# A change to a kernel

A Trainium2 kernel in raw Bass. Each change is traced through the code before it is run; then its result is given, and at the end why.

## The inputs

From the reference program:

~~~python
kernel_name = 'mk_macaron_d1_jaxref_r8_4bf8b1'
~~~

The reference program's inputs, by name, type and shape:

~~~text
L0_attn_x: float32 [4, 512, 256]
L0_attn_Wq: float32 [256, 256]
L0_attn_bq: float32 [256]
L0_attn_Wk: float32 [256, 256]
L0_attn_bk: float32 [256]
L0_attn_Wv: float32 [256, 256]
L0_attn_bv: float32 [256]
L0_attn_Wo: float32 [256, 256]
L0_attn_bo: float32 [256]
L0_ffn_Wg: float32 [8, 256, 256]
L0_ffn_Wu: float32 [8, 256, 256]
L0_ffn_Wd: float32 [8, 256, 256]
L0_ffn_Wr: float32 [256, 8]
L0_ffn_temperature: float32 [1]
~~~

## The kernel

This version passes the check below. Parts that the changes do not touch are left out, as marked.

~~~python
import concourse.bass as bass
from concourse import mybir
from contextlib import ExitStack
F32 = mybir.dt.float32
F32R = mybir.dt.float32r
BF16 = mybir.dt.bfloat16
I32 = mybir.dt.int32
ALU = mybir.AluOpType
ACT = mybir.ActivationFunctionType
AX = mybir.AxisListType
P = 128
BATCH, T, D = 4, 512, 256
E, F = 8, 256
H = 16
HD = D // H
KT = D // P
FT = F // P
NT = BATCH * T // P
QT = T // P
EPS = 1e-5
GOLD = 0.36787944117144233
LOWER = 0.21231792754821915
UPPER = 0.5
MASKED = -1.0e30
RSQRT_SEED = float(0x5F3759DF)
CB = E * FT
NBLOCK = 2 * BATCH
NCH = NBLOCK * CB
LAG = 2
NG, NA = 3, 3
NHID, NHT = 3, 2
NWB, NWD, NSTAGE, NST = 2, 2, 3, 3
GH = 4
GR = H // GH
HT = T // 2
HM = P // HD
Q_PARTS = (0, 0, 0, 1, 1, 2)
K_PARTS = (0, 1, 2, 0, 1, 0)
KROWS = len(Q_PARTS) * HD
SROWS = KROWS + 2
LAYOUT = [[(0, 0, 0)], [(1, 0, 0)], [(0, 1, 0), (0, 3, 384)], [(1, 1, 0), (1, 3, 384)],
          [(0, 2, 0), (1, 2, 256)]]
WHERE = {(h, j): (k, c) for k, row in enumerate(LAYOUT) for h, j, c in row}
PB = len(LAYOUT)
GB = 2 * PB
MASKS = 3
CONSTS = 9
ROUTE_PIECES = 5
RSTD_PIECES = 4
def f32(ap):
    return ap.bitcast(F32)
class Chain:
    def __init__(self, eng, sem):
        self.eng, self.sem, self.count = eng, sem, 0
    def __call__(self, ins):
        self.count += 1
        ins.then_inc(self.sem, 1)
        self.eng.wait_ge(self.sem, self.count)
M0, PERIOD = 27.1, 4.55
def schedule():
    at = []
    def put(t, *items):
        at.extend((t, it) for it in items)
    for n in range(NCH):
        put(n, ("g", n, 0))
        put(n + 0.17, ("g", n, 1))
        put(n + 0.18, ("t", n))
        put(n + 0.34, ("u", n, 0))
        put(n + 0.50, ("u", n, 1))
        put(n + 0.51, ("h", n))
        for i in range(QT):
            put(n + LAG + 0.66 + 0.08 * i, ("d", n, i))
        put(n + 0.85, ("hi", n))
        put(n + 1.5, ("lo", n))
    for q in range(NBLOCK):
        put(CB * (q + 1) + LAG - 1 + 0.95, ("add", q))
    for e in range(E):
        put(2 * e - 7.5 if e else -20, ("ld", e))
        put(2 * e - 3.0 if e else -8.6, ("sg", e))
        put(2 * e + 0.05 if e >= NWD else 2 * e - 2.02, ("sd", e))
        put(2 * e + 0.2, ("wds", e))
    for k in range(2):
        put(2 * (E + k) - 5.5, ("la", k))
        put(2 * (E + k) - 1.0, ("sa", k))
    for b, t in enumerate((-21, -6.0, -1.0, 3.0)):
        put(t, ("ldx", b))
    wt_at = {0: 1.0}
    put(-9.4, ("small",))
    put(-9.3, ("ln", 0, 0), ("ln", 0, 1))
    put(-9.2, ("xt", 0, 0), ("xt", 0, 1))
    put(-8.3, ("z", 0))
    put(1.0, ("wt", 0))
    for k in range(RSTD_PIECES):
        put(-9.5, ("rstd", 0, k))
    for k in range(ROUTE_PIECES):
        put(-7.9 + 0.1 * k, ("route", 0, k))
    for q in range(1, NBLOCK):
        start = CB * (q - 1) + {4: 2.2, 6: 6.8, 7: 8.2}.get(q, 5.0)
        for k in range(RSTD_PIECES):
            put(start + 0.25 * k, ("rstd", q, k))
        put(start + 1.2, ("ln", q, 0))
        put(start + 1.4, ("ln", q, 1))
        put(start + 2.0, ("xt", q, 0))
        put(start + 2.4, ("xt", q, 1))
        put(start + 3.0, ("z", q))
        for k in range(ROUTE_PIECES):
            put(start + 3.75 + 0.35 * k, ("route", q, k))
        wt_at[q] = start + 5.8
        put(wt_at[q], ("wt", q))
    for m in range(NBLOCK * E):
        put(max(2 * m - 1.7, wt_at[m // E] + 0.35), ("wb", m))
        if m >= E:
            put(2 * m + 0.1, ("wdl", m))
    for b in range(BATCH):
        meet = [M0 + PERIOD * (b * GR + g) for g in range(GR + 1)]
        head = meet[0] - (9.8 if b else 7.65)
        for k in range(RSTD_PIECES):
            put(head - 1.4 + 0.25 * k, ("arstd", b, k))
        put(head - 0.4, ("aln", b, 0))
        put(head - 0.2, ("aln", b, 1))
        for f in range(2):
            put(head + 2.3 * f, ("x", b, f))
            for u in range(4):
                put(head + 2.3 * f + 0.5 + 0.4 * u, ("qk", b, f, u))
                put(head + 2.3 * f + 0.7 + 0.4 * u, ("ql", b, f, u))
        for f in range(2):
            put(meet[0] + 1.0 + 0.5 * f if b else head + 4.4 + 0.5 * f, ("v", b, f))
        for g in range(GR):
            loads = (head + 3.9, head + 4.0, head + 4.7, meet[2] - 1.5)
            put(max(loads[g], meet[g - 1] - 1.5 if g else 0), ("st", b, g))
            for k in range(GH * QT):
                put(meet[g] - PERIOD + 0.15 + 0.27 * k if b + g else meet[0] - 2.1 + 0.115 * k, ("max", b, g, k))
            put(meet[g], ("mt", b, g))
            put(meet[g] + 0.35, ("mx", b, g))
            for r in range(GB):
                put(meet[g] + 1.1 + 0.33 * r, ("exp", b, g, r))
            put(meet[g + 1] + 0.45, ("pv", b, g))
            put(meet[g + 1] + 1.3, ("t1", b, g))
        for p in range(2):
            put(meet[GR] + 2.4 + 0.2 * p, ("t2", b, p))
            put(meet[GR] + 3.0 + 0.5 * p, ("wo", b, p))
    assert len({it for _, it in at}) == len(at)
    return spaced({it: t for t, it in at})
def spaced(t):
    follower = {"qk": "ql", "mt": "mx"}
    moved = True
    while moved:
        moved = False
        uses = sorted((it for it in t if it[0] in RING), key=lambda it: t[it])
        for before, it in zip(uses, uses[NA:]):
            left = t[before] + DELAY[LAST[before[0]]][before[0]] + 0.01
            if t[it] < left:
                if it[0] in follower:
                    t[(follower[it[0]],) + it[1:]] += left - t[it]
                t[it] = left
                moved = True
                break
    return [(x, it) for it, x in t.items()]
DELAY = {
    "act": {"t": 0.19, "hi": 0.34, "xt": 0.12, "x": 0.12, "route": -0.25, "wt": 0.08, "qk": 0.14, "ql": 0.16, "v": 0.45,
            "max": 0.0, "mt": 0.08, "exp": 0.06, "pv": 0.48, "t2": 0.12},
    "dve": {"t": 0.32, "h": 0.19, "add": 0.07, "xt": 0.25, "x": 0.25, "z": 0.38, "qk": 0.26, "ql": 0.26, "max": 0.05,
            "mt": 0.2, "t1": 0.12, "t2": 0.24, "wo": 0.4},
    "pool": {"exp": 0.2},
    "sp": {"wt": 0.2, "ql": 0.4, "add": 0.3},
}
def order_of(at, engine):
    late = DELAY.get(engine, {})
    return [it for _, it in sorted(((t + late.get(it[0], 0.0), it) for t, it in at), key=lambda x: x[0])]
LAST = {k: "act" for k in ("wt", "v", "exp", "pv")} | {
    k: "dve" for k in ("xt", "x", "z", "qk", "max", "mt", "t1", "t2", "wo")}
RING = ("xt", "z", "wt", "x", "qk", "v", "max", "mt", "exp", "pv", "t1", "t2", "wo")
def build(nc, A, out):
    with ExitStack() as ctx:
        def sb(name, shape, dt=F32):
            return ctx.enter_context(nc.sbuf_tensor(name, shape, dt))
        def sem(name):
            return ctx.enter_context(nc.semaphore(name))
        def bank(name):
            return ctx.enter_context(nc.psum_tensor(name, [P, 512], F32))
        def dram(name, shape, dt):
            return nc.dram_tensor(name, shape, dt, kind="Internal").ap()
        at = schedule()
        PE_ORDER, ACT_ORDER, DVE_ORDER, POOL_ORDER, SP_ORDER = (
            order_of(at, e) for e in ("pe", "act", "dve", "pool", "sp"))
        USE = {it: k for k, it in enumerate(it for it in PE_ORDER if it[0] in RING)}
        XN_BEFORE, latest = {}, {}
        for it in ACT_ORDER:
            if it[0] in ("ln", "aln"):
                if it[2] in latest:
                    XN_BEFORE[it] = latest[it[2]]
                latest[it[2]] = ("xt" if it[0] == "ln" else "x",) + it[1:]
        x_res = sb("x_res", [P, NT, D])
        wgu_hi = sb("wgu_hi", [P, E, KT, 2 * F], F32R)
        wgu_lo = sb("wgu_lo", [P, E, KT, 2 * F], F32R)
        wd = [sb(f"wd{i}", [P, FT, 2 * D], F32R) for i in range(NWD)]
        wa = sb("wa", [P, 4, KT, 2 * D], F32R)
        wr = sb("wr", [P, KT, 2 * E], F32R)
        temp = sb("temp", [P, 1])
        half_rt = sb("half_rt", [P, 1])
        bq = sb("bq", [P, KT])
        bk = sb("bk", [P, KT])
        rows = sb("rows", [2, 2, D], F32R)
        ones = sb("ones", [2, P], F32R)
        sel = sb("sel", [2, 1])
        ident = sb("ident", [P, P])
        rev = sb("rev", [P, QT, E])
        mask = sb("mask", [P, T], BF16)
        stats = sb("stats", [P, NT, 6])
        mv = sb("mv", [P, NT, 2])
        var = sb("var", [P, NT])
        rstd = sb("rstd", [P, NT])
# ... lines 213 to 220 left out
        wb = [sb(f"wb{i}", [P, T]) for i in range(NWB)]
        wt = sb("wt", [QT * E, P])
        z = sb("z", [P, QT, E])
        th = sb("th", [P, QT, E])
# ... lines 225 to 250 left out
        def over(name, shape, dt, at):
            return nc.alloc_sbuf_tensor_at(name, shape, dt, offset=at)
# ... lines 253 to 281 left out
        gu_full = sem("gu_full")
        gu_free = sem("gu_free")
        tanh_done = sem("tanh_done")
        hw_done = sem("hw_done")
        hi_done = sem("hi_done")
        lo_done = sem("lo_done")
# ... lines 288 to 314 left out
        def full(it):
            return USE[it] + 1
        def rbank(it):
            return ra[USE[it] % NA]
        def emptied(it):
            return ra_free[USE[it] % NA], USE[it] // NA + 1
        def loads_of(n, ring, first):
            return sum(1 for k in range(first, n + 1) if k % ring == n % ring)
        with nc.Block() as block:
            @block.tensor
            def _(pe):
                mm = nc.tensor.matmul
                def transpose(o, in_):
                    return nc.tensor.transpose(o, in_, ident[:, :])
                pe.wait_ge(consts, 2)
                for it in PE_ORDER:
# ... lines 331 to 335 left out
                    if kind in ("g", "u"):
# ... lines 337 to 339 left out
                        if c == 0:
                            if n % CB == 0 and not s:
                                pe.wait_ge(*emptied(("xt", q, 0)))
                                pe.wait_ge(*emptied(("xt", q, 1)))
                            if q == 0 and f == 0 and not s:
                                pe.wait_ge(g_lo, e + 1)
                            if k >= NG:
                                pe.wait_ge(gu_free, k - NG + 1)
                        b_, col = gu[k % NG][:, :], s * F + f * P
                        w_hi, w_lo = wgu_hi[:, e, c, col:col + P], wgu_lo[:, e, c, col:col + P]
# ... lines 350 to 354 left out
                    if kind == "d":
# ... lines 356 to 371 left out
                        if i == QT - 1:
                            last.then_inc(down_done, 1)
                    if kind in ("xt", "x"):
                        m = it[2]
                        if kind == "xt":
                            pe.wait_ge(ln_done, 2 * (2 * it[1] + m + 1))
                        else:
# ... lines 379 to 384 left out
                    if kind == "z":
                        q = it[1]
                        pe.wait_ge(*emptied(("xt", q, 0)))
                        pe.wait_ge(*emptied(("xt", q, 1)))
                        pe.wait_ge(r_lo, 1)
                        for i in range(QT):
# ... lines 391 to 394 left out
                        last.then_inc(ra_full, 1)
                    if kind == "wt":
                        pe.wait_ge(wts_done, it[1] + 1)
                        transpose(o[0:QT * E, 0:P], wts[:, :, :].rearrange("p e i -> p (e i)")).then_inc(ra_full, 1)
                    if kind == "qk":
                        b, f, u = it[1:]
                        m, w, tok = u // 2, u % 2, slice(f * HT, (f + 1) * HT)
# ... lines 402 to 410 left out
                    if kind in ("v", "wo"):
                        w = 2 if kind == "v" else 3
                        hi, lo = (x2_hi, x2_lo) if kind == "v" else (ct_hi[it[2]], ct_lo[it[2]])
                        if kind == "wo":
                            pe.wait_ge(*emptied(("t2",) + it[1:]))
                        pe.wait_ge(rows_done, 2)
                        for i in range(2):
# ... lines 418 to 420 left out
                            for c in range(KT):
                                w_hi, w_lo = wa[:, w, c, 0:D], wa[:, w, c, D:2 * D]
                                mm(b_, hi[:, c, tok], w_hi, start=False, stop=False)
                                mm(b_, hi[:, c, tok], w_lo, start=False, stop=False)
                                last = mm(b_, lo[:, c, tok], w_hi, start=False, stop=c == KT - 1)
                        last.then_inc(ra_full, 1)
                    if kind == "max":
                        b, g, s = it[1:]
                        G, hh, i = b * GR + g, s // QT, s % QT
# ... lines 430 to 433 left out
                    if kind == "mt":
                        G = it[1] * GR + it[2]
                        pe.wait_ge(*emptied(("max", it[1], it[2], GH * QT - 1)))
                        transpose(o[0:GH * QT, 0:P], mx[G % 2][:, :]).then_inc(ra_full, 1)
                    if kind == "exp":
                        b, g, r = it[1:]
                        G, pr = b * GR + g, r // PB
# ... lines 441 to 449 left out
                    if kind == "pv":
                        b, g = it[1:]
                        G = b * GR + g
# ... lines 453 to 475 left out
            def _(act):
# ... lines 477 to 481 left out
                def normalise(dst, t):
                    return nc.scalar.activation(dst, x_res[:, t, :], ACT.Identity, scale=rstd[:, t:t + 1],
                                                bias=shift[:, t:t + 1])
                for it in ACT_ORDER:
                    kind = it[0]
                    if kind in RING:
                        o, freed = rbank(it), ra_free[USE[it] % NA]
                    if kind in ("xt", "wt", "x", "qk", "v", "mt", "exp", "pv", "t2"):
                        act.wait_ge(ra_full, full(it))
                    if kind == "small":
# ... lines 492 to 506 left out
                        nc.scalar.activation(wd[e % NWD][:, :, 0:D], stage[e % NSTAGE][:, :, 2 * F:2 * F + D],
                                             ACT.Copy).then_inc(d_hi, 1)
                    if kind == "sa":
                        k = it[1]
                        i = (E + k) % NSTAGE
                        act.wait_ge(stage_in[i], 48 * ((E + k) // NSTAGE) + 32)
                        for w in range(2):
                            ins = nc.scalar.activation(wa[:, 2 * k + w, :, 0:D], stage[i][:, :, w * D:(w + 1) * D],
                                                       ACT.Copy)
                        ins.then_inc(a_hi, 1)
                    if kind in ("ln", "aln"):
                        b, m = it[1] % BATCH, it[2]
                        if kind == "ln":
                            act.wait_ge(st_done, it[1] + 1)
                        else:
                            act.wait_ge(ast_done, b + 1)
                        if it in XN_BEFORE:
                            act.wait_ge(ra_full, full(XN_BEFORE[it]))
                        for i in range(2):
                            ins = normalise(xn[m][:, i, :], b * QT + 2 * m + i)
                            ins.then_inc(ln_done if kind == "ln" else aln_done, 1)
                    if kind == "xt":
                        q, m = it[1:]
                        nc.scalar.activation(xt_hi[q % 2][:, :, m * HT:(m + 1) * HT],
                                             o[:, :].rearrange("p (c t) -> p c t", c=KT),
                                             ACT.Copy).then_inc(xhi_done, 1)
                    if kind == "route" and it[2] == 0:
                        act.wait_ge(*emptied(("z", it[1])))
                        act.wait_ge(rows_done, 2)
                        nc.scalar.activation(th[:, :, :], z[:, :, :], ACT.Tanh, scale=half_rt[:, 0:1]).then_inc(th_done, 1)
                    if kind == "route" and it[2] == 1:
                        act.wait_ge(nd_done, it[1] + 1)
                        nc.scalar.activation(near[:, 0, :, :], ndist[:, :, :], ACT.Exp, scale=1.0 / 0.1)
                        nc.scalar.activation(near[:, 1, :, :], ndist[:, :, :], ACT.Exp, scale=1.0 / 0.3).then_inc(te_done, 1)
                    if kind == "wt":
                        q = it[1]
                        if q > 0:
                            act.wait_ge(w_st, 16 * q)
                        nc.scalar.activation(wt[:, :], o[0:QT * E, 0:P], ACT.Copy).then_inc(freed, 1)
                    if kind == "t":
                        n = it[1]
                        act.wait_ge(gu_full, 2 * n + 1)
                        if n >= NHID:
                            act.wait_ge(lo_done, n - NHID + 1)
                        nc.scalar.activation(hid[n % NHID][:, :], gu[2 * n % NG][:, :], ACT.Tanh,
                                             scale=0.5).then_inc(tanh_done, 1)
                    if kind == "hi":
                        n = it[1]
                        act.wait_ge(hw_done, n + 1)
                        if n >= NHT:
                            act.wait_ge(down_done, n - NHT + 1)
                        nc.scalar.activation(ht_hi[n % NHT][:, :], hid[n % NHID][:, :], ACT.Copy).then_inc(hi_done, 1)
                    if kind == "x":
                        b, f = it[1:]
                        if f == 0 and b > 1:
                            act.wait_ge(ra_full, full(("wo", b - 2, 1)))
                        nc.scalar.activation(x2_hi[:, :, f * HT:(f + 1) * HT], o[:, :].rearrange("p (c t) -> p c t", c=KT),
                                             ACT.Copy).then_inc(x2hi_done, 1)
                    if kind == "qk":
                        b, f, u = it[1:]
                        k, bias = b * 8 + f * 4 + u, (bq, bk)[u % 2]
                        if k >= 2:
                            act.wait_ge(qk_st[k % 2], 16 * (k // 2))
                        nc.scalar.activation(parts[k % 2][:, 0, :], o[:, 0:HT], ACT.Identity,
                                             bias=bias[:, u // 2:u // 2 + 1]).then_inc(qk_h, 1)
                    if kind == "ql":
                        b, f, u = it[1:]
                        k = b * 8 + f * 4 + u
                        act.wait_ge(*emptied(("qk", b, f, u)))
                        nc.scalar.activation(parts[k % 2][:, 1, :], rest[:, :], ACT.Copy).then_inc(qk_m, 1)
                    if kind == "v":
                        b, f = it[1:]
                        act.wait_ge(consts, 8)
                        if b > 0:
                            act.wait_ge(ra_full, full(("pv", b - 1, GR - 1)))
                        ins = nc.scalar.activation(vf[:, 2 * f:2 * f + 2, :, 0:HD],
                                                   o[:, :].rearrange("p (i h c) -> p i h c", i=2, c=HD), ACT.Copy)
                        ins.then_inc(freed, 1)
                    if kind == "mt":
                        G = it[1] * GR + it[2]
                        if G > 0:
                            act.wait_ge(mx_ld[(G - 1) % NST], 32 * ((G - 1) // NST + 1))
                        nc.scalar.activation(mp[:, 0, :], o[0:GH * QT, 0:P], ACT.Copy).then_inc(mh_done, 1)
                    if kind == "mx":
                        G = it[1] * GR + it[2]
                        act.wait_ge(*emptied(("mt",) + it[1:]))
                        if G >= NST:
                            act.wait_ge(ra_full, full(("exp", (G - NST) // GR, (G - NST) % GR, GB - 1)))
                        for c in range(2):
                            act.dma_start(q_st[KROWS + c:KROWS + c + 1, G % NST, :, :].rearrange("a h t -> a (h t)"),
                                          mp[:, c, :]).then_inc(mx_ld[G % NST], 16)
                    if kind == "exp":
                        b, g, r = it[1:]
                        if r == 0 and b + g > 0:
                            prev = ("pv", b, g - 1) if g else ("pv", b - 1, GR - 1)
                            act.wait_ge(ra_full, full(prev))
                        nc.scalar.activation(probs[:, r // PB, r % PB, :], o[:, :], ACT.Exp,
# ... lines 604 to 616 left out
            def _(dve):
                link = Chain(dve, own)
                a3 = (slice(None),) * 3
                def wide(ap):
                    return ap.unsqueeze(2).to_broadcast([P, QT, E])
                def rstd_piece(b, k):
# ... lines 623 to 632 left out
                    if k == 2:
                        link(nc.vector.tensor_scalar(v, mv[:, tile, 1], EPS, None, ALU.add))
                        link(nc.vector.tensor_scalar(y.bitcast(I32), v.bitcast(I32), -0.5, RSQRT_SEED, ALU.mult, ALU.add))
                    for _ in range((0, 0, 1, 2)[k]):
                        link(nc.vector.tensor_tensor(tmp, y, v, ALU.mult))
                        link(nc.vector.scalar_tensor_tensor(out=tmp, in0=tmp, scalar=-0.5, in1=y, op0=ALU.mult,
                                                            op1=ALU.mult))
                        link(nc.vector.scalar_tensor_tensor(out=y, in0=tmp, scalar=1.5, in1=y, op0=ALU.add,
                                                            op1=ALU.mult))
                    if k == 3:
                        return nc.vector.scalar_tensor_tensor(out=shift[:, tile], in0=mv[:, tile, 0], scalar=-1.0, in1=y,
                                                              op0=ALU.mult, op1=ALU.mult)
                def best(vals):
                    link(nc.vector.tensor_reduce(out=top[:, :], in_=vals, axis=AX.X, op=ALU.max))
                    link(nc.vector.tensor_tensor(eq[a3], vals, wide(top[:, :]), ALU.is_equal))
                    link(nc.vector.tensor_tensor(eq[a3], eq[a3], rev[a3], ALU.mult))
                    link(nc.vector.tensor_reduce(out=top[:, :], in_=eq[a3], axis=AX.X, op=ALU.max))
                def route_piece(q, k):
                    if k == 0:
                        dve.wait_ge(th_done, q + 1)
                        nc.vector.tensor_scalar(inh[a3], th[a3], 0.5, 0.5 - GOLD, ALU.mult, ALU.add)
                        link(nc.vector.tensor_scalar(zone[a3], th[a3], 2.0 * UPPER - 1.0, None, ALU.is_le))
                        nc.vector.scalar_tensor_tensor(out=ndist[a3], in0=inh[a3], scalar=-1.0, in1=inh[a3],
# ... lines 656 to 658 left out
                    if k == 1:
                        best(ndist[a3])
                        link(nc.vector.tensor_tensor(pick[a3], rev[a3], wide(top[:, :]), ALU.is_equal))
                        link(nc.vector.scalar_tensor_tensor(out=second[a3], in0=pick[a3], scalar=MASKED, in1=ndist[a3],
                                                            op0=ALU.mult, op1=ALU.add))
                    if k == 2:
                        best(second[a3])
                        link(nc.vector.tensor_tensor(eq[a3], rev[a3], wide(top[:, :]), ALU.is_equal))
                        link(nc.vector.tensor_tensor(pick[a3], pick[a3], eq[a3], ALU.add))
                    if k == 3:
                        dve.wait_ge(te_done, q + 1)
                        nc.vector.tensor_tensor(near[:, 0, :, :], near[:, 0, :, :], zone[a3], ALU.mult)
                        link(nc.vector.tensor_tensor(near[:, 1, :, :], near[:, 1, :, :], pick[a3], ALU.mult))
                        link(nc.vector.tensor_reduce(out=sums[:, 0:2, :], in_=near[:, :, :, :], axis=AX.X, op=ALU.add))
                        link(nc.vector.tensor_scalar(sums[:, 2, :], sums[:, 0, :], 1e-8, None, ALU.is_lt))
                    if k == 4:
                        nc.vector.tensor_tensor(pick[a3], near[:, 1, :, :], wide(sums[:, 2, :]), ALU.mult)
                        link(nc.vector.tensor_tensor(sums[:, 3, :], sums[:, 1, :], sums[:, 2, :], ALU.mult))
                        nc.vector.tensor_tensor(zone[a3], near[:, 0, :, :], pick[a3], ALU.add)
                        link(nc.vector.tensor_tensor(sums[:, 3, :], sums[:, 3, :], sums[:, 0, :], ALU.add))
                        link(nc.vector.tensor_scalar(sums[:, 3, :], sums[:, 3, :], 1e-8, None, ALU.max))
                        link(nc.vector.reciprocal(sums[:, 3, :], sums[:, 3, :]))
                        if q > 0:
                            dve.wait_ge(ra_full, full(("wt", q - 1)))
                        nc.vector.scalar_tensor_tensor(out=wts[:, :, :].rearrange("p e i -> p i e"), in0=zone[a3],
                                                       scalar=0.25, in1=wide(sums[:, 3, :]), op0=ALU.mult,
                                                       op1=ALU.mult).then_inc(wts_done, 1)
                for it in DVE_ORDER:
# ... lines 687 to 689 left out
                    if kind == "small":
# ... lines 691 to 695 left out
                        link(nc.vector.scalar_tensor_tensor(out=rows[:, :, :], in0=f32(rows_hi[:, :, :]), scalar=sel[:, 0:1],
                                                            in1=rows_in[:, :, :], op0=ALU.mult, op1=ALU.add))
                        link(nc.vector.reciprocal(half_rt[:, :], temp[:, :]))
                        nc.vector.tensor_scalar(half_rt[:, :], half_rt[:, :], 0.5, None, ALU.mult).then_inc(rows_done, 1)
# ... lines 700 to 704 left out
                    if kind == "sd":
                        e = it[1]
                        dve.wait_ge(d_hi, e + 1)
                        nc.vector.tensor_tensor(wd[e % NWD][:, :, D:2 * D], stage[e % NSTAGE][:, :, 2 * F:2 * F + D],
                                                f32(wd[e % NWD][:, :, 0:D]), ALU.subtract).then_inc(d_lo, 1)
                    if kind == "sa":
                        k = it[1]
                        i = (E + k) % NSTAGE
                        dve.wait_ge(a_hi, k + 1)
                        for w in range(2):
                            ins = nc.vector.tensor_tensor(wa[:, 2 * k + w, :, D:2 * D], stage[i][:, :, w * D:(w + 1) * D],
                                                          f32(wa[:, 2 * k + w, :, 0:D]), ALU.subtract)
                        ins.then_inc(a_lo, 1)
                    if kind in ("rstd", "arstd"):
                        q, k = it[1:]
                        b = q % BATCH
                        if k == 0 and kind == "rstd" and q < BATCH:
                            dve.wait_ge(x_in[b], 16)
                        if k == 0 and kind == "rstd" and q >= BATCH:
                            dve.wait_ge(*emptied(("wo", b, 0)))
                            dve.wait_ge(*emptied(("wo", b, 1)))
                        if k == 0 and kind == "arstd":
                            dve.wait_ge(x_done, 2 * b + 2)
                        ins = rstd_piece(b, k)
                        if ins is not None:
                            ins.then_inc(st_done if kind == "rstd" else ast_done, 1)
                    if kind == "xt":
                        q, m = it[1:]
                        half = slice(m * HT, (m + 1) * HT)
                        dve.wait_ge(xhi_done, 2 * q + m + 1)
                        nc.vector.tensor_tensor(xt_lo[q % 2][:, :, half], o[:, :].rearrange("p (c t) -> p c t", c=KT),
                                                f32(xt_hi[q % 2][:, :, half]), ALU.subtract).then_inc(freed, 1)
                    if kind == "z":
                        dve.wait_ge(ra_full, full(it))
                        nc.vector.tensor_reduce(out=z[a3], in_=o[:, 0:QT * 2 * E].rearrange("p (i s e) -> p i e s", i=QT, s=2),
                                                axis=AX.X, op=ALU.add).then_inc(freed, 1)
                    if kind == "route":
                        route_piece(*it[1:])
                    if kind == "t":
                        n = it[1]
                        tb = hid[n % NHID][:, :]
                        dve.wait_ge(tanh_done, n + 1)
                        nc.vector.scalar_tensor_tensor(out=tb, in0=tb, scalar=1.0, in1=gu[2 * n % NG][:, :], op0=ALU.add,
                                                       op1=ALU.mult).then_inc(gu_free, 1)
                    if kind == "h":
                        n = it[1]
                        tb = hid[n % NHID][:, :]
                        dve.wait_ge(gu_full, 2 * n + 2)
                        dve.wait_ge(gu_free, 2 * n + 1)
                        nc.vector.tensor_tensor(tb, tb, gu[(2 * n + 1) % NG][:, :], ALU.mult).then_inc(gu_free, 1)
                    if kind == "lo":
                        n = it[1]
                        dve.wait_ge(hi_done, n + 1)
                        nc.vector.tensor_tensor(ht_lo[n % NHT][:, :], hid[n % NHID][:, :], f32(ht_hi[n % NHT][:, :]),
                                                ALU.subtract).then_inc(lo_done, 1)
                    if kind == "add":
                        q = it[1]
                        b = q % BATCH
                        dve.wait_ge(down_done, CB * (q + 1))
                        for m in range(2):
                            xt = x_res[:, b * QT + 2 * m:b * QT + 2 * m + 2, :].rearrange("p i d -> p (i d)")
                            nc.vector.tensor_tensor(xt, dn[m][:, :], xt, ALU.add).then_inc(x_done, 1)
                    if kind == "x":
                        b, f = it[1:]
                        dve.wait_ge(x2hi_done, 2 * b + f + 1)
                        half = slice(f * HT, (f + 1) * HT)
                        nc.vector.tensor_tensor(x2_lo[:, :, half], o[:, :].rearrange("p (c t) -> p c t", c=KT),
                                                f32(x2_hi[:, :, half]), ALU.subtract).then_inc(freed, 1)
                    if kind == "qk":
                        b, f, u = it[1:]
                        k, bias = b * 8 + f * 4 + u, (bq, bk)[u % 2]
                        dve.wait_ge(qk_h, k + 1)
                        if k > 0:
                            dve.wait_ge(qk_l, k)
                        nc.vector.scalar_tensor_tensor(out=rest[:, :], in0=o[:, 0:HT], scalar=bias[:, u // 2:u // 2 + 1],
                                                       in1=parts[k % 2][:, 0, :], op0=ALU.add,
                                                       op1=ALU.subtract).then_inc(freed, 1)
                    if kind == "ql":
                        b, f, u = it[1:]
                        k = b * 8 + f * 4 + u
                        dve.wait_ge(qk_m, k + 1)
                        nc.vector.tensor_tensor(parts[k % 2][:, 2, :], rest[:, :], parts[k % 2][:, 1, :],
                                                ALU.subtract).then_inc(qk_l, 1)
                    if kind == "max":
                        b, g, s = it[1:]
                        w = (s % QT + 1) * P
                        if b + g + s == 0:
                            dve.wait_ge(consts, 7)
                        dve.wait_ge(ra_full, full(it))
                        nc.vector.tensor_tensor_reduce(out=junk[:, USE[it] % NA, 0:w], in0=o[:, 0:w], in1=mask[:, T - w:T], scale=1.0,
                                                       scalar=-3.0e38, op0=ALU.add, op1=ALU.max,
                                                       accum_out=mx[(b * GR + g) % 2][:, s:s + 1]).then_inc(freed, 1)
                    if kind == "mt":
                        dve.wait_ge(mh_done, it[1] * GR + it[2] + 1)
                        nc.vector.tensor_tensor(mp[:, 1, :], o[0:GH * QT, 0:P], mp[:, 0, :], ALU.subtract).then_inc(freed, 1)
                    if kind == "t1":
                        b, g = it[1:]
                        heads = o[:, :].rearrange("p (n c) -> p n c", c=2 * HD)
                        dve.wait_ge(ra_full, full(it))
                        link(nc.vector.reciprocal(rec[:, :], heads[:, :, HD]))
                        nc.vector.tensor_tensor(
                            cn[:, :, g * GH * HD:(g + 1) * GH * HD].rearrange("p i (h f) -> p i h f", f=HD),
                            o[:, :].rearrange("p (i h c) -> p i h c", i=QT, c=2 * HD)[:, :, :, 0:HD],
                            rec[:, :].rearrange("p (i h) -> p i h", i=QT).unsqueeze(3).to_broadcast([P, QT, GH, HD]),
                            ALU.mult).then_inc(freed, 1)
                    if kind == "t2":
                        dve.wait_ge(chi_done, 2 * it[1] + it[2] + 1)
                        nc.vector.tensor_tensor(ct_lo[it[2]][:, :, :], o[:, :].rearrange("p (c t) -> p c t", c=KT),
                                                f32(ct_hi[it[2]][:, :, :]), ALU.subtract).then_inc(freed, 1)
                    if kind == "wo":
                        b, p = it[1:]
                        xt = x_res[:, b * QT + 2 * p:b * QT + 2 * p + 2, :].rearrange("p i d -> p (i d)")
                        dve.wait_ge(ra_full, full(it))
                        nc.vector.tensor_tensor(xt, o[:, :], xt, ALU.add).then_inc(freed, 1)
            @block.gpsimd
            def _(pool):
                chain = Chain(pool, consts)
                chain(nc.gpsimd.memset(ident[:, :], 0.0))
                chain(nc.gpsimd.affine_select(out=ident[:, :], in_=ident[:, :], compare_op=ALU.not_equal, fill=1.0, base=0,
                                              pattern=[[-1, P]], channel_multiplier=1))
                chain(nc.gpsimd.memset(ones_f[:, :], 1.0))
                chain(nc.gpsimd.iota(sel[:, :], pattern=[[0, 1]], base=0, channel_multiplier=-1,
                                     allow_small_or_imprecise_dtypes=True))
                chain(nc.gpsimd.iota(rev[:, :, :], pattern=[[0, QT], [-1, E]], base=E, channel_multiplier=0,
                                     allow_small_or_imprecise_dtypes=True))
                chain(nc.gpsimd.memset(mask[:, :], 0.0))
                chain(nc.gpsimd.affine_select(out=mask[:, T - P:T], in_=mask[:, T - P:T], compare_op=ALU.is_ge, fill=MASKED,
                                              base=0, pattern=[[-1, P]], channel_multiplier=1))
                chain(nc.gpsimd.memset(vf[:, :, :, HD:2 * HD], 1.0))
                chain(nc.gpsimd.memset(k_st[KROWS:SROWS, :, :, :], -1.0))
                assert chain.count == CONSTS
                def keep_causal(view, n):
                    nc.gpsimd.affine_select(out=view, in_=view, compare_op=ALU.is_ge, fill=0.0, base=0,
                                            pattern=[[0, n], [1, P]], channel_multiplier=-1).then_inc(mk_done, 1)
                for it in POOL_ORDER:
                    kind = it[0]
                    if kind == "hi":
                        n = it[1]
                        m = n // FT
                        tb = hid[n % NHID][:, :]
                        pool.wait_ge(gu_free, 2 * n + 2)
                        pool.wait_ge(wb_ld[m % NWB], 16 * (m // NWB + 1))
                        nc.gpsimd.tensor_tensor(tb, tb, wb[m % NWB][:, :], ALU.mult).then_inc(hw_done, 1)
                    if kind == "exp" and it[3] % PB == PB - 1:
                        pr = it[3] // PB
                        pool.wait_ge(*emptied(it))
                        keep_causal(probs[:, pr, :, 0:P], 5)
                        keep_causal(probs[:, pr, 2:4, 3 * P:4 * P], 2)
                        keep_causal(probs[:, pr, 4:5, 2 * P:3 * P], 1)
            @block.sync
            def _(sp):
                for it in SP_ORDER:
                    kind = it[0]
                    if kind == "ldx":
                        b = it[1]
                        sp.dma_start(x_res[:, b * QT:(b + 1) * QT, :],
                                     A["x"][b].rearrange("(i p) d -> p i d", p=P)).then_inc(x_in[b], 16)
                    if kind == "ld":
                        e = it[1]
                        i = e % NSTAGE
                        if e >= NSTAGE:
                            sp.wait_ge(g_lo, e - NSTAGE + 1)
                            sp.wait_ge(d_lo, e - NSTAGE + 1)
                        for w, name in enumerate(("Wg", "Wu", "Wd")):
                            sp.dma_start(stage[i][:, :, w * D:(w + 1) * D],
                                         A[name][e].rearrange("(k p) f -> p k f", p=P)).then_inc(stage_in[i], 16)
                    if kind == "la":
                        k = it[1]
                        i = (E + k) % NSTAGE
                        sp.wait_ge(g_lo, E + k - NSTAGE + 1)
                        sp.wait_ge(d_lo, E + k - NSTAGE + 1)
                        for w in range(2):
                            sp.dma_start(stage[i][:, :, w * D:(w + 1) * D],
                                         A[("WqT", "WkT", "WvT", "WoT")[2 * k + w]].rearrange("(k p) o -> p k o", p=P)
                                         ).then_inc(stage_in[i], 16)
                    if kind == "wds":
                        e = it[1]
                        sp.wait_ge(d_lo, e + 1)
                        sp.dma_start(wd_dram[e], f32(wd[e % NWD][:, :, :]).rearrange("p f d -> p (f d)")
                                     ).then_inc(wd_st[e % NWD], 16)
                    if kind == "wdl":
                        m = it[1]
                        e = m % E
                        sp.wait_ge(wd_st[e % NWD], 16 * (e // NWD + 1))
                        if m - NWD < E:
                            sp.wait_ge(wd_st[(m - NWD) % NWD], 16 * ((m - NWD) // NWD + 1))
                        sp.wait_ge(down_done, FT * (m - NWD + 1))
                        sp.dma_start(f32(wd[m % NWD][:, :, :]).rearrange("p f d -> p (f d)"), wd_dram[e]
                                     ).then_inc(wd_ld[m % NWD], 16)
                    if kind == "wt":
                        q = it[1]
                        sp.wait_ge(*emptied(it))
                        sp.dma_start(wts_dram[q].rearrange("e i t -> (e i) t"), wt[:, :]).then_inc(w_st, 16)
                    if kind == "wb":
                        m = it[1]
                        sp.wait_ge(w_st, 16 * (m // E + 1))
                        if m >= NWB:
                            sp.wait_ge(hw_done, FT * (m - NWB + 1))
                        src = wts_dram[m // E, m % E].rearrange("i t -> (i t)").unsqueeze(0).to_broadcast([P, T])
                        sp.dma_start(wb[m % NWB][:, :], src).then_inc(wb_ld[m % NWB], 16)
                    if kind == "ql":
                        b, f, u = it[1:]
                        k = b * 8 + f * 4 + u
# ... lines 908 to 910 left out
                    if kind == "st":
# ... lines 912 to 915 left out
                        if G >= NST:
                            sp.wait_ge(ra_full, full(("exp", (G - NST) // GR, (G - NST) % GR, GB - 1)))
                        heads = slice(g % 2 * GH * HD, (g % 2 + 1) * GH * HD)
                        for w, (stack, parts_of) in enumerate(((q_st, Q_PARTS), (k_st, K_PARTS))):
                            for j, part in enumerate(parts_of):
                                sp.dma_start(stack[j * HD:(j + 1) * HD, G % NST, :, :],
                                             qk_dram[b, 2 * m + w, part][heads, :].rearrange("(h f) t -> f h t", f=HD)
                                             ).then_inc(st_ld[G % NST], 16)
                    if kind == "add" and it[1] >= BATCH:
                        q = it[1]
                        b = q % BATCH
# ... lines 927 to 930 left out
def kernel(**inputs):
# ... lines 932 to 934 left out
    def raw(name):
        return np.asarray(inputs["L0_" + name])
    def row(name):
        return np.ascontiguousarray(np.broadcast_to(raw(name)[None, :], (P, raw(name).shape[0])))
# ... lines 939 to 954 left out
    A = {n: nc.dram_tensor("in_" + n, a.shape, mybir.dt.from_np(a.dtype), kind="ExternalInput").ap()
         for n, a in arrays.items()}
    out = nc.dram_tensor("out_x", (BATCH * T, D), F32, kind="ExternalOutput").ap()
# ... lines 958 to 961 left out
~~~

## The check

Each version is built for the chip and then run in the instruction-level simulator with its race detector on. The run must end, and the outputs must be finite and agree with the reference within bounds. A version can fail by a data race, a semaphore race, a deadlock, NaN or inf, wrong values, a read of memory that it has not written, or a refusal by the build. The simulator fills memory that was never written with NaN and refuses most reads of bytes that still belong to an earlier tile. The race detector takes semaphore waits and drains, with what follows from them, as order. Queue order serves between TensorE's matmuls and transposes, except in the row-tile case below; on another engine it does not order a compute instruction's write after an earlier compute instruction's read, whatever the distance. It also counts as data races, when nothing orders them, two engines on one PSUM bank and 32-partition quadrant, reads included; two matmuls from different row tiles of one tiling mode into one bank and quadrant; and two Pool instructions in which different Q7 cores both read or both write the same 16 partitions, the cores being counted from each operand's start partition. A wait on an engine's compute instruction covers its earlier compute instructions. Most reads of SBUF or PSUM bytes last written under another tensor's name are refused, padding included.

## Change 1, to the kernel above

~~~diff
--- before.py
+++ after.py
@@ -71,7 +71,7 @@
         for i in range(QT):
             put(n + LAG + 0.66 + 0.08 * i, ("d", n, i))
         put(n + 0.85, ("hi", n))
-        put(n + 1.5, ("lo", n))
+        put(n + 1.3, ("lo", n))
     for q in range(NBLOCK):
         put(CB * (q + 1) + LAG - 1 + 0.95, ("add", q))
     for e in range(E):
@@ -157,11 +157,11 @@
                 break
     return [(x, it) for it, x in t.items()]
 DELAY = {
-    "act": {"t": 0.19, "hi": 0.34, "xt": 0.12, "x": 0.12, "route": -0.25, "wt": 0.08, "qk": 0.14, "ql": 0.16, "v": 0.45,
+    "act": {"t": 0.19, "hi": 0.16, "xt": 0.12, "x": 0.12, "route": -0.25, "wt": 0.08, "qk": 0.14, "ql": 0.16, "v": 0.45,
             "max": 0.0, "mt": 0.08, "exp": 0.06, "pv": 0.48, "t2": 0.12},
-    "dve": {"t": 0.32, "h": 0.19, "add": 0.07, "xt": 0.25, "x": 0.25, "z": 0.38, "qk": 0.26, "ql": 0.26, "max": 0.05,
+    "dve": {"t": 0.32, "h": 0.32, "add": 0.07, "xt": 0.25, "x": 0.25, "z": 0.38, "qk": 0.26, "ql": 0.26, "max": 0.05,
             "mt": 0.2, "t1": 0.12, "t2": 0.24, "wo": 0.4},
-    "pool": {"exp": 0.2},
+    "pool": {"exp": 0.2, "hi": -0.33},
     "sp": {"wt": 0.2, "ql": 0.4, "add": 0.3},
 }
 def order_of(at, engine):
@@ -552,7 +552,7 @@
                                              scale=0.5).then_inc(tanh_done, 1)
                     if kind == "hi":
                         n = it[1]
-                        act.wait_ge(hw_done, n + 1)
+                        act.wait_ge(gu_free, 2 * n + 2)
                         if n >= NHT:
                             act.wait_ge(down_done, n - NHT + 1)
                         nc.scalar.activation(ht_hi[n % NHT][:, :], hid[n % NHID][:, :], ACT.Copy).then_inc(hi_done, 1)
@@ -750,7 +750,7 @@
                         n = it[1]
                         tb = hid[n % NHID][:, :]
                         dve.wait_ge(gu_full, 2 * n + 2)
-                        dve.wait_ge(gu_free, 2 * n + 1)
+                        dve.wait_ge(hw_done, n + 1)
                         nc.vector.tensor_tensor(tb, tb, gu[(2 * n + 1) % NG][:, :], ALU.mult).then_inc(gu_free, 1)
                     if kind == "lo":
                         n = it[1]
@@ -842,7 +842,7 @@
                         n = it[1]
                         m = n // FT
                         tb = hid[n % NHID][:, :]
-                        pool.wait_ge(gu_free, 2 * n + 2)
+                        pool.wait_ge(gu_free, 2 * n + 1)
                         pool.wait_ge(wb_ld[m % NWB], 16 * (m // NWB + 1))
                         nc.gpsimd.tensor_tensor(tb, tb, wb[m % NWB][:, :], ALU.mult).then_inc(hw_done, 1)
                     if kind == "exp" and it[3] % PB == PB - 1:
~~~

### Trace

1. The diff, hunk by hunk.
 - `lo` nominal time goes from n+1.5 to n+1.3: DVE order; `ht_lo`, `hid`, `lo_done`.
 - `DELAY["act"]["hi"]` goes from 0.34 to 0.16: position of the `ht_hi` copy in the ACT order.
 - `DELAY["dve"]["h"]` goes from 0.19 to 0.32: position of the up-multiply in the DVE order.
 - `DELAY["pool"]["hi"] = -0.33` is new: position of the `wb` multiply in the Pool order.
 - ACT `hi` waits on `gu_free` 2n+2 instead of `hw_done` n+1.
 - DVE `h` waits on `hw_done` n+1 instead of `gu_free` 2n+1.
 - Pool `hi` waits on `gu_free` 2n+1 instead of 2n+2.
 No buffer, bank, shape or operand changes.

2. The new chain on `hid[n % NHID]`. ACT `t` writes tanh, then `tanh_done`. DVE `t` does (tanh+1)*gate, then `gu_free`. Pool multiplies by `wb`, then `hw_done`. DVE `h` multiplies by up, then `gu_free`. ACT `hi` copies to `ht_hi`, then `hi_done`. DVE `lo` subtracts, then `lo_done`. The arithmetic is the same product with two factors swapped, so values move only by fp32 rounding.

3. Does `gu_free` still count in the order t(n), h(n), t(n+1)? The DVE times are t(n) = n+0.18+0.32 = n+0.50, h(n) = n+0.51+0.32 = n+0.83, t(n+1) = n+1.50. For n=0 these are 0.50, 0.83, 1.50; for n=64 they are 64.50, 64.83, 65.50; the last pair, n=127, gives 127.50, 127.83. The counts 2n+1 and 2n+2 therefore still name t(n) and h(n). All increments come from DVE, so the semaphore itself is sound.

4. Is the same-buffer ordering kept? DVE `h` lost its own-engine wait on `gu_free` 2n+1. Pool performs `pool.wait_ge(gu_free, 2 * n + 1)` before its multiply, and DVE `h` waits `hw_done` n+1, so t(n) is complete by transitivity. ACT `hi` waits for h(n), which orders it after Pool as well. The reuse of `hid` by t(n+3) still waits `lo_done` n+1. Reuse of `wb[m % NWB]` by SP waits `hw_done` at FT*(m-NWB+1), still incremented by the instruction that reads `wb`. No race shows here.

5. `lo` at n+1.3: is it after its producer's position? ACT `hi` sits at n+0.85+0.16 = n+1.01 and DVE `lo(n)` at n+1.30, before DVE t(n+1) at n+1.50. `lo(n)` waits `hi_done` n+1, and ACT hi(n) precedes ACT t(n+1), which sits at n+1.37. That pair makes no cycle by itself.

6. The PSUM side: g(n) uses k=2n and waits `gu_free` 2n-2, that is h(n-2); u(n) uses k=2n+1 and waits 2n-1, that is t(n-1). Because h now also depends on Pool, g(2,0) on PE depends on `hw_done` 1. PE's position 2.0 is after `wt` 0 at 1.0, so PE has issued the first weight transpose by then. In PE order around 1.0 the items are g(1,0), wt(0), g(1,1) at 1.17, u(1,0) at 1.34. g(1,0) has k=2, below NG=3, and does not wait on `gu_free`. PE is not blocked ahead of wt(0).

7. What does the first Pool multiply need? `pool.wait_ge(wb_ld[m % NWB], 16 * (m // NWB + 1))` with n=0, m=0 needs `wb_ld[0]` at 16. That comes from SP `wb` 0, placed at max(-1.7, 1.0+0.35) = 1.35, which first does `sp.wait_ge(w_st, 16 * (m // E + 1))` = 16. `w_st` is raised by SP `wt` 0 at 1.0+0.2 = 1.20, which first does `sp.wait_ge(*emptied(it))`.

8. Who satisfies `emptied(("wt", 0))`? The earliest RING uses in PE order are xt(0,0) and xt(0,1) at -9.2, z(0) at -8.3 and wt(0) at 1.0, so USE is 0, 1, 2, 3. wt(0) lies on bank 0 and `emptied` returns `ra_free[0]`, 2. The first increment is DVE `xt` (0,0); the second is ACT `wt`: `nc.scalar.activation(wt[:, :], o[0:QT * E, 0:P], ACT.Copy).then_inc(freed, 1)`. The next use of bank 0 is USE 6, placed long after.

9. Where does ACT `wt` 0 stand relative to ACT `hi` 0? The `wt` time is 1.0+0.08 = 1.08. The `hi` time is now 0+0.85+0.16 = 1.01; before the change it was 0.85+0.34 = 1.19. The order on ACT has flipped: hi(0) now comes before wt(0).

10. Could `spaced` rescue this order? It only raises times of RING items and their followers; `hi` is not in RING. For wt(0), the use three before is xt(0,0), with `left` = -9.2+0.25+0.01 = -8.94, below 1.0. wt(0) stays at 1.0, and any raise would only move it later.

11. Does ACT really stop at hi(0)? It executes `act.wait_ge(gu_free, 2 * n + 2)` = 2. Count 1 is DVE t(0), which runs. Count 2 is DVE h(0), which does `dve.wait_ge(hw_done, n + 1)` = 1. No other instruction raises `gu_free` sooner: t(1) is behind h(0) in the DVE order.
 The cycle closes: ACT hi(0) → DVE h(0) → Pool hi(0) → SP wb(0) → SP wt(0) → ACT wt(0), which is queued behind ACT hi(0). The wait stands in ACT's in-order stream; the Trainium skill describes the ScalarE queue as strict FIFO, so wt(0) cannot pass it.

12. Could some other path supply `wb_ld[0]` or `w_st`? The printed increments are only the SP DMAs for `wb` and `wt`. The `rows_done` and `th_done` parts of routing happen near -8, well ahead, so `wts_done` 1 is reached; the block is solely the ACT copy.

13. Later blocks, briefly. For q=1, wt lies at 5.0+5.8 = 10.8 and chunk 16 starts at 16; for q=7 wt lies at 96+8.2+5.8 = 110 against chunk 112. ACT hi(16) at 17.01 and hi(112) at 113.01 follow their `wt` copies. Only block 0 has the inversion.

14. Forecast. No race or wrong value was found on `hid`, `gu` or `wb`. The wait cycle of step 11 is met at chunk 0 on every schedule, because it depends only on static engine orders. The run is expected to stop with ACT, DVE, Pool and SP waiting on each other, PE following at g(2,0).

Verdict before the run: it deadlocks (chance of passing: 2 in 100).

### Result

The version deadlocked.

~~~text
DeadlockException: Deadlock detected!
simulate(): machine quiescent with 40 timeline(s) still parked — deadlock:
  core 0 I-10333: parked on SemWait { wait: SyncWait { sync_type: semaphore, id: 122, ant_name: Some("wb_ld0"), wait_mode: sem_ge_imm, wait_value: Some(16), wait_reg: None }, receive_overhead_ns: 35 }
  core 0 I-10870: parked on SemWait { wait: SyncWait { sync_type: semaphore, id: 133, ant_name: Some("ra_free0"), wait_mode: sem_ge_imm, wait_value: Some(2), wait_reg: None }, receive_overhead_ns: 0 }
  core 0 I-126: parked on SemWait { wait: SyncWait { sync_type: semaphore, id: 125, ant_name: Some("gu_free"), wait_mode: sem_ge_imm, wait_value: Some(2), wait_reg: None }, receive_overhead_ns: 29 }
  core 0 I-5953: parked on SemWait { wait: SyncWait { sync_type: semaphore, id: 125, ant_name: Some("gu_free"), 
~~~

## Trying a fix

Steps 7 to 11 already found this fault. The message's `wb_ld0` at 16 is Pool `hi` 0, `ra_free0` at 2 is SP `wt` 0, and `gu_free` at 2 in I-126 is PE at g(2,0); the later `gu_free` entry is likely ACT `hi` 0. The rest is cut off.

~~~diff
--- before.py
+++ after.py
@@ -85,10 +85,10 @@
     for b, t in enumerate((-21, -6.0, -1.0, 3.0)):
         put(t, ("ldx", b))
-    wt_at = {0: 1.0}
+    wt_at = {0: -1.0}
     put(-9.4, ("small",))
     put(-9.3, ("ln", 0, 0), ("ln", 0, 1))
     put(-9.2, ("xt", 0, 0), ("xt", 0, 1))
     put(-8.3, ("z", 0))
-    put(1.0, ("wt", 0))
+    put(-1.0, ("wt", 0))
     for k in range(RSTD_PIECES):
         put(-9.5, ("rstd", 0, k))
~~~

ACT `wt` 0 moves to -0.92, ahead of `hi` 0 at 1.01. SP `wt` 0 and `wb` 0 move to -0.80 and -0.65, ahead of Pool `hi` 0 at 0.52. Routing 0 ends near -7.5, and `wt` 0 keeps use number 3, so bank counts stand. `lo(n)` still separates `h(n)` from `t(n+1)`. The remaining risk lies in left-out lines and in attention work newly tied to Pool through `h`. Chance of passing: 88 in 100.

The patched version passed the check.

The run confirms that the static order was the fault and that no second failure lay behind it; the patched version was not run on a chip. The patch cures the cycle and keeps all of change 1. It also moves work on PE, which now meets wt(0), with its `wts_done` wait, before the matmuls of chunk 0. The `wt_at` line was not tested alone, so its need is not proven. No other printed block needs mending.

## Why change 1 failed

The rule is in the code: each engine runs the static list from `order_of`, and a wait blocks everything behind it on that engine. Before the change, ACT had wt(0) at 1.08 and hi(0) at 1.19, so the copy that starts the path to the first `wb` load ran ahead of the wait that needed it.

A chip would hang too: the wait cycle lies in the instruction streams, and the Trainium skill's debugging page lists unsatisfiable semaphore waits as a cause of hangs. Not run on a chip.

The trace in hindsight. The forecast was right. Step 9 decided it, with 1.01 against 1.08 on ACT, and step 11 closed the cycle; the values that the message prints were worked out in steps 7, 8 and 11. Step 13 says "Only block 0 has the inversion" after working out two blocks; q=4 (wt at 56, chunk 64) and q=6 (92.6, chunk 96) also have nominal times well ahead of their chunks. The pass of the patched version settles that doubt. It also bears out steps 3 and 4 on the `gu_free` counts and `hid` reuse, since it keeps the new Pool and DVE order. Step 12 rested on the printed increments only, and the message agrees with it.

To carry over. When a change moves an item in a statically ordered engine list or makes its wait depend on another engine's work, follow that wait back through every producer, for the first trip and for each later one where the order may differ, and check that none of them stands, on its own engine, behind a wait that depends on it.
